# A change to a kernel

A Trainium2 kernel in raw Bass. Each change is traced through the code before it is run; then its result is given, and at the end why.

## The inputs

From the reference program:

~~~python
kernel_name = 'mk_gnn_preln_d4_gnn_r16_2e2a41'
~~~

The reference program's inputs, by name, type and shape:

~~~text
x: float32 [625, 768]
src: int32 [10000]
dst: int32 [10000]
edge_type_3: int32 [10000]
node_type_3: int32 [625]
L0_gnn_W1: float32 [768, 2048]
L0_gnn_a1_src: float32 [4, 512]
L0_gnn_a1_dst: float32 [4, 512]
L0_gnn_b1: float32 [2048]
L0_gnn_W2: float32 [2048, 768]
L0_gnn_a2_src: float32 [1, 768]
L0_gnn_a2_dst: float32 [1, 768]
L0_gnn_b2: float32 [768]
L1_gnn_W1: float32 [768, 2048]
L1_gnn_att_src1: float32 [4, 512]
L1_gnn_att_dst1: float32 [4, 512]
L1_gnn_b1: float32 [2048]
L1_gnn_W2: float32 [2048, 768]
L1_gnn_att_src2: float32 [1, 768]
L1_gnn_att_dst2: float32 [1, 768]
L1_gnn_b2: float32 [768]
L2_gnn_node_emb: float32 [3, 128]
L2_gnn_w_rel1: float32 [3, 896, 896]
L2_gnn_w_root1: float32 [896, 896]
L2_gnn_b1: float32 [896]
L2_gnn_w_rel2: float32 [3, 896, 768]
L2_gnn_w_root2: float32 [896, 768]
L2_gnn_b2: float32 [768]
L2_gnn_w_rel3: float32 [3, 768, 768]
L2_gnn_w_root3: float32 [768, 768]
L2_gnn_b3: float32 [768]
L3_gnn_W1: float32 [768, 768]
L3_gnn_a_src1: float32 [8, 96]
L3_gnn_a_dst1: float32 [8, 96]
L3_gnn_b1: float32 [768]
L3_gnn_W2: float32 [768, 768]
L3_gnn_a_src2: float32 [1, 768]
L3_gnn_a_dst2: float32 [1, 768]
L3_gnn_b2: float32 [768]
~~~

## The kernel

This version passes the check below. Parts that the changes do not touch are left out, as marked.

~~~python
import numpy as np
import concourse.bass as bass
from concourse import mybir
from contextlib import ExitStack
F32, F32R, F16, BF16 = mybir.dt.float32, mybir.dt.float32r, mybir.dt.float16, mybir.dt.bfloat16
U16, I32 = mybir.dt.uint16, mybir.dt.int32
ALU, ACT, AX = mybir.AluOpType, mybir.ActivationFunctionType, mybir.AxisListType
N, D, E, R, TD = 625, 768, 10000, 3, 128
NT = 5
P = N // NT
NP = 628
HC = NP // 2
ET = E // P
EG = 4
NG = ET // EG
BANK = 512
BANKS = 8
# ... lines 18 to 20 left out
SLOPE, EPS, ABSENT, FLOOR = 0.2, 1e-5, -1e37, -1e30
PASSES = ((0, 0), (0, 1), (1, 0))
GAT_HEADS = {0: (4, 512), 1: (4, 512), 3: (8, 96)}
# ... lines 24 to 26 left out
class Signals:
    def __init__(self, sems, known):
        self.sems, self.known, self.counts, self.seen = sems, known, dict.fromkeys(sems, 0), {}
    def up(self, name, *key, by=1):
        self.counts[name] += by
        self.seen[key] = (name, self.counts[name])
        return self.sems[name], by
    def same(self, key, *other):
        self.seen[other] = self.seen[key]
    def at(self, *key):
        name, value = self.known.get(key, (next(iter(self.sems)), 1))
        return self.sems[name], value
def groups(w):
    return ((0, 4, 256), (4, 1, 256)) if w <= 256 else ((0, 2, BANK), (2, 2, BANK), (4, 1, BANK))
def tick(l, h, t):
# ... lines 42 to 45 left out
    if t + 1 < NT:
        yield ("mask_rows", l, h, t + 1)
    if 1 <= t <= NT:
# ... lines 49 to 59 stand in the diff
        for t in range(heads * NT + 3):
            h, d = t // NT, t % NT
            if h < heads:
# ... lines 63 to 69 left out
            if h > 1 and d == 2:
                yield ("elu_sum", l, h - 2, 0)
            if 0 < t <= heads * NT:
                yield ("softmax", l, (t - 1) // NT, (t - 1) % NT)
# ... lines 74 to 80 stand in the diff
                yield ("aggregate", l, h - 1, 0)
            if h > 1 and d == 0:
                yield ("aggregate_rest", l, h - 2, 0)
            if h > 1 and d == 1:
                yield ("elu", l, h - 2, 0)
# ... lines 86 to 148 stand in the diff
        if l == 1 and t == 5:
            yield ("split", ("relation", 1, 0, 0, 384), 0)
# ... lines 151 to 181 left out
def steps():
# ... lines 183 to 190 left out
    yield from gat_steps(0)
    yield from gat_steps(1)
    yield from rgcn_steps()
# ... lines 194 to 211 stand in the diff
            f0 = RGCN_CHUNKS[i][c][0]
            out[s] = [(I[f"rel_{i}"][r, 128 * k:128 * k + 128, f0:f0 + w], 128, w) for k in range(RGCN_IN[i])]
        if s[0] == "combine":
            _, i, c, f = s
            f0 = RGCN_CHUNKS[i][c][0] + 128 * f
            out[s] = [(I[f"root_{i}"][128 * k:128 * k + 128, f0:f0 + 128], 128, 128) for k in range(RGCN_IN[i])]
# ... lines 218 to 234 stand in the diff
            for n in range(len(W)):
                size = 256 if n < wide else WMAX
# ... lines 237 to 244 left out
        def staged(n):
            _, rows, w = W[n]
            return stage[:rows, stage_col[n]:stage_col[n] + w]
        def pair(n, part, w=None):
            _, rows, width = W[n]
            return pairs[:rows, part, pair_col[n]:pair_col[n] + (w or width)]
        def split_limit(s):
            if s[0] == "split":
# ... lines 253 to 258 stand in the diff
                    return used
            else:
                return 0
            return next((n for n in range(used, len(W)) if (pair_before[n] or 0) >= used), len(W))
        names = ["psum_filled", "psum_free_dve", "psum_free_act", "weights_used", "weights_hi",
# ... lines 264 to 270 stand in the diff
        names += [f"x_first{d}" for d in range(NT)]
        dmas = ([f"weight_in{i}" for i in range(LOADS)] + [f"x_in{i}" for i in range(2)]
# ... lines 273 to 275 left out
        sems = {n: ctx.enter_context(nc.semaphore(n)) for n in names + dmas}
        G = Signals(sems, known)
        up, at = G.up, G.at
        base = -(-nc.sbuf_base // 32) * 32
        def sb(name, shape, dt, off):
            off = -(-off // 32) * 32
            return nc.alloc_sbuf_tensor_at(name, shape, dt, offset=base + off)
# ... lines 283 to 286 left out
        og = o1 + 9 * tile_b
        def sg(name, shape, dt, size):
            nonlocal og
            t = sb(name, shape, dt, og)
            og += -(-size // 32) * 32
            return t
        Hg = sg("Hg", [P, NT, 2, 1024], F32R, NT * 2 * 1024 * 4)
        AT = sg("AT", [P, NT, 2, NP], F32R, NT * 2 * NP * 4)
        oprob = og
# ... lines 296 to 302 stand in the diff
        rden = sg("rden", [P, NT], F32, 32)
        asp = sg("asp", [P, 2, 8, NT], F32, 2 * 8 * NT * 4)
# ... lines 305 to 311 stand in the diff
        ol = o1 + 7 * tile_b
        MT = sb("MT", [P, R, NT, 2, NP], F32R, ol); ol += R * NT * 2 * NP * 4
        Hl = sb("Hl", [P, NT, R, 2, WMAX], F32R, ol); ol += NT * R * 2 * WMAX * 4
# ... lines 315 to 334 left out
        first = sc("first", [NG, 2, NT], F32, 8 * NT)
# ... lines 336 to 352 left out
        oa = -(-max(og, ol) // 32) * 32
        def sa(name, shape, dt, size):
            nonlocal oa
            t = sb(name, shape, dt, oa)
            oa += -(-size // 32) * 32
            return t
# ... lines 359 to 367 stand in the diff
        hn = sa("hn", [P, D], F32, D * 4)
        ident = sa("ident", [128, 128], F32, 512)
        b1t = sa("b1t", [128, 16], F32, 64)
# ... lines 371 to 385 left out
        x_scr = nc.dram_tensor("x_scratch", [3, N, D], F32).ap()
# ... lines 387 to 389 left out
        fill_of, place, user = {}, [], {}
        def slot(q):
            s0 = place[q] * BANK
            return ps[:, s0:min(s0 + 2 * BANK, BANKS * BANK)]
        def halves(q, rows, n=HC):
            return slot(q).rearrange("p (c n) -> p c n", c=2)[:rows, :, :n]
        def pitched(q):
            return slot(q)[:P, :NT * 128].rearrange("p (j c) -> p j c", j=NT)[:, :, :P]
        def h2(ap):
            return ap.rearrange("p (c n) -> p c n", c=2)
# ... lines 400 to 416 left out
        def row_dest(s, s0, n, part, w):
            if s[0] == "project":
                c0 = s[2] * w % 1024
                return Hg[:, s0:s0 + n, part, c0:c0 + w]
# ... lines 421 to 428 stand in the diff
            return XB if l == 3 and h % 2 else AT
        gat_projects = [s for s in STEPS if s[0] in ("project", "project2")]
# ... lines 431 to 435 left out
        def last_piece(s):
            _, l, h = s
            heads = GAT_HEADS[l][0]
# ... lines 439 to 441 left out
        heads_order = {s[1:]: i for i, s in enumerate(x for x in STEPS if x[0] == "scores")}
        soft_order = {s[1:]: i for i, s in enumerate(x for x in STEPS if x[0] == "softmax")}
        agg_order = {s[1:]: i for i, s in enumerate(x for x in STEPS if x[0] == "aggregate")}
        agg_list = list(agg_order)
# ... lines 446 to 453 left out
        xr = {k: i for i, k in enumerate(xr_keys)}
        combine_order = {s: i for i, s in enumerate(x for x in STEPS if x[0] == "combine")}
        combine_list = list(combine_order)
        def agg_key(l, h, f):
            return (l, h, f) if l < 3 else (l, h)
# ... lines 459 to 463 left out
        block = ctx.enter_context(nc.Block())
        @block.tensor
# ... lines 466 to 475 stand in the diff
                for last_user in sorted({user[b] for b in mine if b in user}):
                    pe.wait_ge(*at("free", last_user))
                for b in mine:
                    user[b] = q
                return q
# ... lines 481 to 497 stand in the diff
                                if g == 0:
                                    if source_ready(s, k) != waited:
                                        waited = source_ready(s, k)
                                        pe.wait_ge(*at(*waited))
                                    pe.wait_ge(*at("weights lo", n))
# ... lines 503 to 509 left out
                                if g == len(gs) - 1 and k < block_k[-1]:
                                    last.then_inc(*up("weights_used", "weights used", n))
# ... lines 512 to 517 stand in the diff
                elif kind == "spread":
                    q = acquire(*s)
                    pe.wait_ge(*at("scores col", *s[1:]))
# ... lines 521 to 534 left out
                elif kind in ("aggregate", "aggregate_rest"):
                    _, l, h, f = s
# ... lines 537 to 551 left out
                elif kind == "output":
                    _, l, d = s
# ... lines 554 to 610 left out
                elif kind == "combine":
                    _, i, c, f = s
                    q = acquire(*s)
                    src = source(("relation", i))
# ... lines 615 to 636 left out
                elif kind == "combine_rows":
                    c = s[1]
                    gs = groups(384)
                    qs = []
                    src = source(("relation", 3))
# ... lines 642 to 701 left out
        def _(pool):
            split = [0]
# ... lines 704 to 769 left out
        def _(act):
            A = nc.scalar.activation
            split = [0]
# ... lines 773 to 781 left out
            def load_x(i):
# ... lines 783 to 788 left out
                src = (x_scr[2] if key[:2] == ("output", 3) else
# ... lines 790 to 798 left out
            def load_vectors(i):
                s = gat_projects[i]
                if i >= 2:
                    act.wait_ge(*at("vectors read", i - 2))
                w = s[3]
                for v, name in enumerate(("a1", "a2")[s[0] == "project2"] + x for x in ("src", "dst")):
                    src = I[f"{name}_{s[1]}"][s[2] * w:s[2] * w + w]
                    act.dma_start(ab[:, i % 2, v, :w], src.partition_broadcast(P)).then_inc(
                        *up(f"att_vec{i % 2}", "vectors in", i, v, by=16))
            def store_x(i, ap, dst):
                act.dma_start(dst, ap).then_inc(*up(f"x_out{i % 2}", "x stored", i, by=16))
            def norm_rows(n, x_ap):
# ... lines 811 to 813 left out
                if l:
                    act.wait_ge(*at("filled", "norm_T", *norm_list[n - 1]))
                A(hn[:, :] if l else h_first[:, d], x_ap, ACT.Relu, bias=nb[:, b, :], scale=rstd[:, b, :]).then_inc(
                    *up("norm_rows", "norm rows", *norm_list[n]))
            def row_hi(s, w):
                for g, (s0, ns, pitch) in enumerate(groups(w)):
                    act.wait_ge(*at("filled", "rows", s, g))
# ... lines 821 to 833 stand in the diff
                    *up("log_counts", "log counts", again, d))
            def transposed_hi(s, dest, name):
                d = s[-1]
                act.wait_ge(*at("filled", *s))
                A(dest[:P, 0:NT, 0, P * d:P * d + P], pitched(fill_of[s]), ACT.Copy).then_inc(
                    *up("att_hi", name + " hi", *s[1:]))
            act.dma_start(b1t[:, :16], I["b1_0"]).then_inc(*up("bias_in", "b1 in", 0, by=16))
# ... lines 841 to 843 left out
            for s in STEPS:
                kind = s[0]
                split_hi(split_limit(s))
                if kind == "load_x":
                    i = xr[s]
                    norm_rows(s[1], x_first[:, s[1]])
                    G.same(("norm rows", 0, s[1]), "x read", i)
                    if s[1] == NT - 1:
                        load_vectors(0)
                        load_vectors(1)
                elif kind == "count":
                    d = s[1]
                    q = fill_of[s]
                    act.wait_ge(*at("filled", *s))
# ... lines 858 to 870 left out
                elif kind == "norm_T":
                    l, d = s[1:]
                    X = XA if l == 2 else XB
                    act.wait_ge(*at("filled", *s))
                    A(X[:, 0:6, 0, P * d:P * d + P].rearrange("p (b k) c -> p b k c", b=2),
                      halves(fill_of[s], 128, 3 * P).rearrange("p b (k c) -> p b k c", k=3), ACT.Copy).then_inc(
                        *up("input_hi", "input hi", l, d))
                elif kind == "rows":
                    s = s[1]
                    kind = s[0]
                    row_hi(s, s[-1])
                    if kind != "relation":
                        i = gat_projects.index(s)
# ... lines 884 to 890 stand in the diff
                elif kind == "scores":
                    l, h = s[1:]
                    n = heads_order[s[1:]]
                    act.wait_ge(*at("filled", "spread", l, h))
# ... lines 895 to 897 left out
                    for i, scale in enumerate((1.0, SLOPE)):
                        A(asb[:, i, :N].rearrange("p (j c) -> p j c", j=NT), pitched(fill_of["spread", l, h]), ACT.Copy,
                          scale=scale).then_inc(*up("score_rows", "scores", n, i))
                    G.same(("scores", n, 1), "score rows", l, h)
                    G.same(("scores", n, 1), "free", fill_of["spread", l, h])
                    if h == GAT_HEADS[l][0]:
                        act.wait_ge(*at("x2 lo", *agg_key(*[k for k in agg_list if k[0] == l][-1])))
                        act.dma_start(b2b[:, :], I[f"b2_{l}"].partition_broadcast(P)).then_inc(
                            *up("bias2_in", "b2 in", l, by=16))
                        load_x(xr["output", l, 0])
                elif kind == "softmax":
# ... lines 909 to 915 stand in the diff
                elif kind == "attention_T":
                    l, h, d = s[1:]
                    if d == 0:
                        if l == 3 and h < 2:
                            act.wait_ge(*at("filled", "rows", ("project", 3, 1, 384), 2))
                        elif l == 3:
                            act.wait_ge(*at("filled", "aggregate", l, h - 2, 0))
# ... lines 923 to 926 left out
                    if (l, h, d) == (1, 4, NT - 1):
                        act.dma_start(nti[:, :], I["node_type"].partition_broadcast(R)).then_inc(
                            *up("small_in", "types in", by=16))
                        act.dma_start(emf[:, :], I["emb"]).then_inc(*up("small_in", "emb in", by=16))
                elif kind == "mean_T":
                    transposed_hi(s, MT[:, s[1]], "mean")
                elif kind == "elu":
                    l, h, f = s[1:]
# ... lines 935 to 948 stand in the diff
                    m = 128 if l < 3 else 96
                    act.wait_ge(*at("elu sum", n))
                    X, xi = x2_place(l, h, f)
                    A(X[:m, xi, 0, :], rl[:m, n % 2, :], ACT.Copy).then_inc(*up("x2_hi", "x2 hi", n))
# ... lines 953 to 974 left out
                elif kind == "combine":
                    _, i, c, f = s
# ... lines 977 to 997 left out
                elif kind == "graph_again":
                    act.wait_ge(*at("filled", "combine_tile", 1, NT - 1))
                    act.wait_ge(*at("graph out", NT - 2))
                    act.wait_ge(*at("graph out", NT - 1))
                    act.dma_start(cg_in[:, :, :], cn_scr.rearrange("(t p) n -> p t n", p=P)).then_inc(
                        *up("graph_in", "graph in", by=16))
                    act.dma_start(b1t[:96, :8], I["b1_3"]).then_inc(*up("bias_in", "b1 in", 3, by=16))
                    load_vectors(len(gat_projects) - 5)
                    load_vectors(len(gat_projects) - 4)
                    for d in range(NT):
                        log_counts(True, d, cw_again)
            for b in range(2):
                act.wait_ge(*at("x stored", len(xr_keys) - 1 - b))
        @block.vector
        def _(dve):
            V = nc.vector
            last_tile = None
            junks = [0]
# ... lines 1016 to 1027 left out
            def finish_tile():
                nonlocal last_tile
                if last_tile is not None:
                    X, xi, m, b, hi, lo = last_tile
# ... lines 1032 to 1066 left out
            def mean_rows(r):
                if r == 0:
                    V.memset(MT[:, :, :, :, N:NP].bitcast(F32), 0.0).then_inc(*up("mean_step", "MT pad"))
                    dve.wait_ge(*at("counts in"))
                for d in range(NT):
                    if r:
# ... lines 1073 to 1079 stand in the diff
                    if d >= 2:
                        dve.wait_ge(*at("mask", True, d - 2))
                    V.tensor_scalar(cw_again[:, d % 2, :N], cg_in[:, d, :N], 1.0, None, ALU.max).then_inc(
# ... lines 1083 to 1091 stand in the diff
                    dve.wait_ge(*at("x in", i))
                    stats(s[1], x_first[:, s[1]])
                elif kind == "norm_T":
                    l, d = s[1:]
                    X = XA if l == 2 else XB
# ... lines 1097 to 1103 left out
                elif kind == "bounds":
                    n = iter(range(30))
                    def step(instruction):
# ... lines 1107 to 1110 left out
                    V.tensor_copy(iota16[:, :], iota32[:, :]).then_inc(*up("count_step", "iota16"))
# ... lines 1112 to 1126 left out
                    V.tensor_copy(edgef[:, :, :], edge32[:, :, :]).then_inc(*up("count_step", "edges float"))
# ... lines 1128 to 1149 left out
                elif kind == "count":
# ... lines 1151 to 1170 left out
                    if d == NT - 1:
# ... lines 1172 to 1176 left out
                        V.reciprocal(cnt1[:, :, :], cnt1[:, :, :]).then_inc(*up("count_step", "degree inverse"))
# ... lines 1178 to 1180 left out
                elif kind == "rows":
                    s = s[1]
                    kind = s[0]
# ... lines 1184 to 1205 stand in the diff
                                    j = junks[0]
                                    junks[0] += 1
                                    if j >= 2:
                                        dve.wait_ge(*at("dot", j - 2))
                                    V.tensor_tensor_reduce(
                                        out=junk[:, j % 2, :pw], in0=rows[:, t, c0:c0 + pw],
# ... lines 1212 to 1224 stand in the diff
                    hb = n % 2
                    heads = GAT_HEADS[l][0]
                    dve.wait_ge(*at("dots", last_piece(s)))
                    if n >= 2:
                        dve.wait_ge(*at("filled", "spread", *list(heads_order)[n - 2]))
                    if h == heads:
                        V.tensor_tensor(asq[:, :, :], asp[:, :, 0, :], asp[:, :, 1, :], ALU.add).then_inc(
# ... lines 1232 to 1247 left out
                elif kind == "mask_rows":
                    l, h, d = s[1:]
                    n = soft_order[s[1:]]
                    dve.wait_ge(*at("score rows", l, h))
                    dve.wait_ge(*at("target scores", l, h))
                    if n >= NT:
# ... lines 1254 to 1276 stand in the diff
                elif kind == "mean_T":
                    transposed_lo(s, MT[:, s[1]], "mean")
                elif kind == "elu":
                    l, h, f = s[1:]
                    n = agg_order[s[1:]]
# ... lines 1282 to 1304 stand in the diff
                    i = xr[s]
                    q = fill_of[s]
                    dve.wait_ge(*at("x and bias", i))
                    dve.wait_ge(*at("filled", *s))
                    if d >= 2:
                        dve.wait_ge(*at("x stored", i - 2))
# ... lines 1311 to 1341 left out
                elif kind == "combine":
                    _, i, c, f = s
# ... lines 1344 to 1346 left out
                    bcol = col + (7 if i == 2 else 0)
# ... lines 1348 to 1365 left out
                    dve.wait_ge(*at("filled", "combine_tile", c, d))
# ... lines 1367 to 1388 left out
                    dve.wait_ge(*at("filled", "combine_tile", 1, NT - 1))
# ... lines 1390 to 1393 left out
def describe(nc, inputs):
    arrays = {}
    for name, a in inputs.items():
        arrays[name] = nc.dram_tensor(f"in_{name}", a.shape, mybir.dt.from_np(a.dtype), kind="ExternalInput").ap()
    return arrays, nc.dram_tensor("out_x", (N, D), F32, kind="ExternalOutput").ap()
# ... lines 1399 to 1408 left out
        rows = 128 if l < 3 else 96
# ... lines 1410 to 1419 left out
def kernel(**inputs):
# ... lines 1421 to 1424 left out
    for _ in range(2):
        nc = bacc.Bacc("TRN2", target_bir_lowering=False, num_devices=1, dynamic_dma_scratch_size=SCRATCH)
        I, out = describe(nc, arrays)
# ... lines 1428 to 1430 left out
~~~

## The check

Each version is built for the chip and then run in the instruction-level simulator with its race detector on. The run must end, and the outputs must be finite and agree with the reference within bounds. A version can fail by a data race, a semaphore race, a deadlock, NaN or inf, wrong values, a read of memory that it has not written, or a refusal by the build. The simulator fills memory that was never written with NaN and refuses most reads of bytes that still belong to an earlier tile. The race detector takes semaphore waits and drains, with what follows from them, as order. Queue order serves between TensorE's matmuls and transposes, except in the row-tile case below; on another engine it does not order a compute instruction's write after an earlier compute instruction's read, whatever the distance. It also counts as data races, when nothing orders them, two engines on one PSUM bank and 32-partition quadrant, reads included; two matmuls from different row tiles of one tiling mode into one bank and quadrant; and two Pool instructions in which different Q7 cores both read or both write the same 16 partitions, the cores being counted from each operand's start partition. A wait on an engine's compute instruction covers its earlier compute instructions. Most reads of SBUF or PSUM bytes last written under another tensor's name are refused, padding included.

## Change 1, to the kernel above

~~~diff
--- before.py
+++ after.py
@@ -49,11 +49,96 @@
         yield ("softmax", l, h, t - 1)
     if 3 <= t < NT + 3:
         yield ("attention_T", l, h, t - 3)
+def rows_of(s):
+    yield ("rows", s)
+    yield ("dots", s)
+def wide_heads(l):
+    heads = 4
+    def chunk(h, i):
+        return ("project", l, 2 * h + i, 256)
+    def scored(h, d):
+        yield ("mask_rows", l, h, d)
+        yield ("score_rows", l, h, d)
+        if d:
+            yield ("softmax", l, h, d - 1)
+    yield chunk(0, 0)
+    yield ("split", chunk(0, 0), 6)
+    yield from rows_of(chunk(0, 0))
+    yield chunk(0, 1)
+    yield ("split", chunk(0, 1), 6)
+    yield from rows_of(chunk(0, 1))
+    for h in range(-1, heads):
+        n = h + 1
+        if h < 2:
+            first, k1 = chunk(h + 2, 0), (2, 4, 6)
+        elif h == 2:
+            first, k1 = ("project2", l, 0, 256), (2, 4, 6)
+        if h >= 0:
+            yield ("aggregate", l, h, 0)
+            if h < 3:
+                yield from rows_of(chunk(n, 1))
+                yield ("split", chunk(n, 1), 6)
+            yield ("aggregate", l, h, 1)
+            yield ("elu", l, h, 0)
+            if n < heads:
+                yield from (("spread", l, n), ("scores", l, n))
+            yield ("elu_sum", l, h, 0)
+            yield ("aggregate", l, h, 2)
+            yield from (("elu_high", l, h, 0), ("elu", l, h, 1))
+            if n < heads:
+                yield from scored(n, 0)
+            yield from (("elu_sum", l, h, 1), ("elu_high", l, h, 1))
+            yield ("aggregate", l, h, 3)
+            yield ("elu", l, h, 2)
+            if n < heads:
+                yield from scored(n, 1)
+            yield from (("elu_sum", l, h, 2), ("elu_high", l, h, 2))
+        if n == heads:
+            yield from (("elu", l, h, 3), ("elu_sum", l, h, 3), ("elu_high", l, h, 3))
+            break
+        yield ("part", first, 0, 4)
+        if h < 0:
+            yield from (("spread", l, n), ("scores", l, n))
+            yield from scored(n, 0)
+            yield from scored(n, 1)
+        else:
+            yield ("elu", l, h, 3)
+        yield from scored(n, 2)
+        if h >= 0:
+            yield from (("elu_sum", l, h, 3), ("elu_high", l, h, 3))
+        yield ("split", first, k1[0])
+        yield from scored(n, 3)
+        yield ("split", first, k1[1])
+        yield ("part", first, 4, 6)
+        yield from scored(n, 4)
+        yield ("split", first, k1[2])
+        yield ("softmax", l, n, 4)
+        if h < 2:
+            second = chunk(h + 2, 1)
+            yield first
+            yield ("rows", first)
+        else:
+            second = first
+        for d in range(3):
+            yield ("attention_T", l, n, d)
+        k = 0 if h < 2 else 6
+        yield ("part", second, k, k + 2)
+        yield ("attention_T", l, n, 3)
+        yield ("attention_T", l, n, 4)
+        if h < 2:
+            yield ("dots", first)
+            yield second
+        else:
+            yield ("split", second, 8)
+            yield ("part", second, 8, 10)
+            yield ("split", second, 10)
+            yield ("part", second, 10, 12)
+            yield ("split", second, 12)
 def gat_steps(l):
     heads, dh = GAT_HEADS[l]
     if l == 3:
         yield ("project", l, 0, 384)
-        yield ("rows", ("project", l, 0, 384))
+        yield from rows_of(("project", l, 0, 384))
         yield from (("spread", l, 0), ("scores", l, 0), ("mask_rows", l, 0, 0))
         yield ("project", l, 1, 384)
         yield ("split", ("project", l, 1, 384), 1)
@@ -74,7 +159,7 @@
             if h > 1 and d == 2:
                 yield ("elu_high", l, h - 2, 0)
             if t == 2:
-                yield ("rows", ("project", l, 1, 384))
+                yield from rows_of(("project", l, 1, 384))
             if t >= 3:
                 yield ("attention_T", l, (t - 3) // NT, (t - 3) % NT)
             if h and d == 4:
@@ -86,63 +171,11 @@
         h = heads - 1
         yield from (("aggregate", l, h, 0), ("aggregate_rest", l, h, 0), ("elu", l, h, 0), ("elu_sum", l, h, 0), ("elu_high", l, h, 0))
     else:
-        for h in range(heads + 1):
-            new = [("project", l, 2 * h + i, 256) for i in range(2)]
-            old = h - 1
-            if h < heads and h != 1:
-                yield new[0]
-            if h > 1:
-                yield from (("elu_sum", l, h - 2, 3), ("elu_high", l, h - 2, 3))
-            if 1 < h < heads:
-                yield ("split", new[0], 1)
-            if h:
-                yield ("softmax", l, old, 4)
-            if h < heads and h != 1:
-                yield ("rows", new[0])
-            if h:
-                for d in range(3, NT):
-                    yield ("attention_T", l, old, d)
-            if h < heads:
-                yield new[1]
-                if h == 0:
-                    yield ("project", l, 2, 256)
-                yield ("rows", new[1])
-            for f in range(4):
-                if h and f != 1:
-                    yield ("aggregate", l, old, f)
-                if h and f == 0:
-                    yield ("aggregate", l, old, 1)
-                if h < heads:
-                    if f == 0:
-                        yield from (("spread", l, h), ("scores", l, h))
-                        if h:
-                            yield ("elu", l, old, 0)
-                        yield ("mask_rows", l, h, 0)
-                    else:
-                        yield from (("score_rows", l, h, f), ("mask_rows", l, h, f + 1))
-                if h and f:
-                    yield ("elu_sum", l, old, f - 1)
-                if h < heads and f:
-                    yield ("softmax", l, h, f - 1)
-                if h and f:
-                    yield ("elu_high", l, old, f - 1)
-                if h and (f or h == heads):
-                    yield ("elu", l, old, f)
-                if h == 0 and f == 3:
-                    yield ("rows", ("project", l, 2, 256))
-                if 0 < h < heads - 1 and f == 1:
-                    yield ("split", ("project", l, 2 * h + 2, 256), 0)
-                if h < heads and f == 0:
-                    yield from (("score_rows", l, h, 0), ("mask_rows", l, h, 1))
-            if h < heads:
-                yield ("attention_T", l, h, 0)
-                yield ("attention_T", l, h, 1)
-                yield from (("score_rows", l, h, 4), ("softmax", l, h, 3), ("attention_T", l, h, 2))
-        yield from (("elu_sum", l, heads - 1, 3), ("elu_high", l, heads - 1, 3))
+        yield from wide_heads(l)
     h = heads
     for c in range(3):
         yield ("project2", l, c, 256)
-        yield ("rows", ("project2", l, c, 256))
+        yield from rows_of(("project2", l, c, 256))
     yield from (("spread", l, h), ("scores", l, h))
     for t in range(NT + 3):
         yield from tick(l, h, t)
@@ -194,18 +227,23 @@
     yield ("graph_again",)
     yield from gat_steps(3)
 def weight_tiles(I):
-    out = {}
+    out, begun = {}, {}
     for l, (heads, dh) in GAT_HEADS.items():
         w1, w2 = I[f"W1_{l}"], I[f"W2_{l}"]
         rows = 128 if l < 3 else 96
-        for s in gat_steps(l):
+        for step in gat_steps(l):
+            s, part = (step[1], step[2:]) if step[0] == "part" else (step, None)
             if s[0] == "project":
                 c, w = s[2:]
-                out[s] = [(w1[128 * k:128 * k + 128, c * w:c * w + w], 128, w) for k in range(6)]
+                tiles = [(w1[128 * k:128 * k + 128, c * w:c * w + w], 128, w) for k in range(6)]
             if s[0] == "project2":
                 c, w = s[2:]
-                out[s] = [(w2[rows * k:rows * k + rows, c * w:c * w + w], rows, w)
-                          for k in range(heads * dh // rows)]
+                tiles = [(w2[rows * k:rows * k + rows, c * w:c * w + w], rows, w)
+                         for k in range(heads * dh // rows)]
+            if s[0] in ("project", "project2"):
+                k0, k1 = part or (begun.get(s, 0), len(tiles))
+                out[step] = tiles[k0:k1]
+                begun[s] = k1
     for s in rgcn_steps():
         if s[0] == "relation":
             _, i, c, r, w = s
@@ -218,17 +256,20 @@
         if s[0] == "combine_rows":
             f0, w = RGCN_CHUNKS[3][s[1]]
             out[s] = [(I["root_3"][128 * k:128 * k + 128, f0:f0 + w], 128, w) for k in range(RGCN_IN[3])]
-    return out
+    return out, begun
 def build(nc, I, out, known):
     ctx = ExitStack()
     with ctx:
         STEPS = list(steps())
-        tiles_of = weight_tiles(I)
-        first_tile, W = {}, []
+        tiles_of, _ = weight_tiles(I)
+        first_tile, W, begun, wend = {}, [], {}, {}
         for s in STEPS:
-            first_tile[s] = len(W)
+            whole = s[1] if s[0] == "part" else s
+            first_tile.setdefault(whole, len(W))
             W += tiles_of.get(s, [])
-        wend = {s: first_tile[s] + len(tiles_of.get(s, [])) for s in STEPS}
+            wend[s] = len(W)
+            if s[0] == "part":
+                begun[whole] = s[3]
         def ring(columns):
             wide = next(first_tile[s] for s in STEPS if s[0] == "relation")
             at_col, before = [], []
@@ -253,6 +294,8 @@
                 used = first_tile[s[1]] + s[2]
             elif s[0] in ("combine", "combine_rows"):
                 used = wend[s]
+            elif s[0] == "rows" and s[1][0] == "project" and s[1][1] < 3:
+                return 0
             elif s[0] == "rows":
                 used = wend[s[1]]
                 if s[1] == ("project2", 1, 2, 256):
@@ -264,7 +307,7 @@
                  "weights_lo", "hi_ready", "lo_ready", "rows_used", "norm_stats", "norm_rows",
                  "norm_scale", "input_hi", "input_lo", "scores_step", "score_rows",
                  "leaky_rows", "masked", "exp_ready", "prob_step", "prob_ready", "x_bias", "att_hi",
-                 "att_lo", "elu_step", "elu_relu", "elu_exp", "x2_hi", "x2_lo", "dve_step", "count_step",
+                 "att_lo", "elu_step", "elu_exp", "x2_hi", "x2_lo", "dve_step", "count_step",
                  "bounds_step", "bounds", "count_rows", "edge_sums", "graph", "pool_const", "pool_step",
                  "x_added", "embed", "embed_hi", "mean_step", "log_counts", "log_mask"]
         names += [f"onehot{i}" for i in range(EG)] + [f"onehot_used{i}" for i in range(EG)]
@@ -296,7 +339,6 @@
         prob = sg("prob", [P, NT, NP], F32, NT * NP * 4)
         lnc = sg("lnc", [P, NT, NP], F32, NT * NP * 4)
         asb = sg("asb", [P, 2, NP], F32, 2 * NP * 4)
-        b2b = sg("b2b", [P, D], F32, D * 4)
         ab = sg("ab", [P, 2, 2, WMAX], F32, 4 * WMAX * 4)
         mx = sg("mx", [P, NT], F32, 32)
         den = sg("den", [P, NT], F32, 32)
@@ -305,7 +347,8 @@
         asq = sg("asq", [P, 2, NT], F32, 2 * NT * 4)
         ad8 = sg("ad8", [P, 2, NT], F32, 2 * NT * 4)
         asad = sg("asad", [P, 2, 2, NT], F32, 4 * NT * 4)
-        full = sg("full", [P, 4, 256], F32, 4096)
+        b2b = sb("b2b", [P, D], F32, og)
+        full = sg("full", [P, NT, 256], F32, NT * 1024)
         junk = sg("junk", [P, 2, WMAX], BF16, 4 * WMAX)
         cg_in = sb("cg_in", [P, NT, NP], U16, oprob)
         cw_again = sb("cw_again", [P, 2, NP], F32, oprob + NT * NP * 2)
@@ -359,9 +402,9 @@
         stage = sa("stage", [128, STAGED], F32, STAGED * 4)
         pairs = sa("pairs", [128, 2, SPLIT], F32R, 2 * SPLIT * 4)
         ort = oa
-        mn = sa("mn", [128, NP], F32, NP * 4)
+        mn = sa("mn", [128, 2, NP], F32, 2 * NP * 4)
         rl = sa("rl", [128, 2, NP], F32, 2 * NP * 4)
-        oa += 2 * NP * 4
+        oa += NP * 4
         xl = sb("xl", [P, 2, D], F32, ort)
         xo = sb("xo", [P, 2, D], F32, ort + 2 * D * 4)
         assert 4 * D * 4 <= 5 * NP * 4
@@ -421,8 +464,8 @@
             if s[0] == "project2":
                 return Hg[:, s0:s0 + n, part, s[2] * w:s[2] * w + w]
             return Hl[:, s0:s0 + n, s[3], part, :w]
-        def copied(s, g):
-            return s[0] == "project" and s[-1] == 256 and g == 0
+        def copied(s):
+            return s[0] == "project" and s[-1] == 256
         def psum_rows(q, n, pitch, w):
             return slot(q)[:P, :n * pitch].rearrange("p (n c) -> p n c", n=n)[:, :, :w]
         def att_of(l, h):
@@ -466,10 +509,13 @@
         def _(pe):
             mm = nc.tensor.matmul
             end = [0]
+            held = set()
             def acquire(*key, banks=2):
                 q = len(place)
                 fill_of[key] = q
-                start = end[0] if end[0] + banks <= BANKS else 0
+                start = end[0]
+                while start + banks > BANKS or held & set(range(start, start + banks)):
+                    start = start + 1 if start < BANKS else 0
                 end[0] = start + banks
                 place.append(start)
                 mine = range(start, start + banks)
@@ -481,17 +527,22 @@
             pe.wait_ge(*at("ident",))
             for s in STEPS:
                 kind = s[0]
-                if kind in ("project", "project2", "relation"):
+                if kind in ("project", "project2", "relation", "part"):
+                    k_from, k_to = s[2:] if kind == "part" else (begun.get(s, 0), None)
+                    if kind == "part":
+                        s = s[1]
                     w = s[-1]
                     src = source(s)
                     gs = groups(w)
-                    qs = []
+                    qs = [fill_of["rows", s, g] for g in range(len(gs))] if k_from else []
                     waited = None
-                    for k0 in range(0, len(src), 2):
+                    for k0 in range(k_from, k_to or len(src), 2):
                         block_k = range(k0, min(k0 + 2, len(src)))
                         for g, (s0, ns, pitch) in enumerate(gs):
                             if k0 == 0:
                                 qs.append(acquire("rows", s, g, banks=-(-ns * pitch // BANK)))
+                                if s[0] == "project2" and s[1] < 3 and s[2] == 0:
+                                    held.update(range(place[qs[g]], place[qs[g]] - (-ns * pitch // BANK)))
                             for k in block_k:
                                 X, xi, rows = src[k]
                                 n = first_tile[s] + k
@@ -512,6 +563,7 @@
                             if block_k[-1] == len(src) - 1:
                                 last.then_inc(*up("psum_filled", "filled", "rows", s, g))
                         if block_k[-1] == len(src) - 1:
+                            held.clear()
                             G.same(("filled", "rows", s, len(gs) - 1), "weights used", n)
                         else:
                             last.then_inc(*up("weights_used", "weights used", n))
@@ -821,13 +873,15 @@
                     q = fill_of["rows", s, g]
                     A(row_dest(s, s0, ns, 0, w), psum_rows(q, ns, pitch, w), ACT.Copy).then_inc(
                         *up("hi_ready", "rows hi", s, g))
-                    if copied(s, g):
+                    if copied(s):
                         i = narrow_projects.index(s)
-                        if i:
+                        if i and g == 0:
                             act.wait_ge(*at("full read", i - 1))
-                        A(full[:, :, :], psum_rows(q, ns, pitch, w), ACT.Copy).then_inc(
-                            *up("hi_ready", "rows full", s))
-                        G.same(("rows full", s), "free", q)
+                        if s[1] and s[2] == g == 0:
+                            act.wait_ge(*at("x and bias", xr["output", s[1] - 1, NT - 1]))
+                        A(full[:, s0:s0 + ns, :], psum_rows(q, ns, pitch, w), ACT.Copy).then_inc(
+                            *up("hi_ready", "rows full", s, g))
+                        G.same(("rows full", s, g), "free", q)
             def log_counts(again, d, whole):
                 act.wait_ge(*at("at least one", again, d))
                 A(whole[:, d % 2, :N], whole[:, d % 2, :N], ACT.Ln).then_inc(
@@ -884,7 +938,7 @@
                         if i + 2 < len(gat_projects) and (gat_projects[i + 2][1] < 3 or s[1] == 3):
                             load_vectors(i + 2)
                         if kind == "project2" and s[2] == 0 and s[1] < 3:
-                            act.wait_ge(*at("elu relu", agg_order[s[1], GAT_HEADS[s[1]][0] - 1, 3]))
+                            act.wait_ge(*at("elu sum", agg_order[s[1], GAT_HEADS[s[1]][0] - 1, 3]))
                             bias = I[f"b1_{s[1] + 1}"]
                             act.dma_start(b1t[:, :bias.shape[1]], bias).then_inc(
                                 *up("bias_in", "b1 in", s[1] + 1, by=16))
@@ -909,7 +963,7 @@
                     l, h, d = s[1:]
                     n = soft_order[s[1:]]
                     act.wait_ge(*at("masked", n))
-                    A(prob[:, d, :N], prob[:, d, :N], ACT.Exp, bias=mx[:, d:d + 1], scale=-1.0,
+                    A(prob[:, d, :N + 1], prob[:, d, :N + 1], ACT.Exp, bias=mx[:, d:d + 1], scale=-1.0,
                       accum_out=den[:, d:d + 1]).then_inc(*up("exp_ready", "exp", n))
                     if h == GAT_HEADS[l][0]:
                         G.same(("exp", n), "rows ready", "attention_T", l, h, d)
@@ -935,14 +989,17 @@
                     n = agg_order[s[1:]]
                     m = 128 if l < 3 else 96
                     q = fill_of[("aggregate", *s[1:])]
-                    act.wait_ge(*at("elu min", n))
                     bcol = 4 * h + f if l < 3 else h
+                    act.wait_ge(*at("b1 in", l))
+                    act.wait_ge(*at("filled", "aggregate", *s[1:]))
                     if n >= 2:
-                        act.wait_ge(*at("x2 lo", *agg_key(*agg_list[n - 2])))
-                    A(h2(rl[:m, n % 2, :]), halves(q, m), ACT.Relu, bias=b1t[:m, bcol:bcol + 1]).then_inc(
-                        *up("elu_relu", "elu relu", n))
-                    G.same(("elu relu", n), "free", q)
-                    A(mn[:m, :], mn[:m, :], ACT.Exp).then_inc(*up("elu_exp", "elu exp", n))
+                        act.wait_ge(*at("elu sum", n - 2))
+                    if (h, f) == (0, 0) and l:
+                        for b in range(2):
+                            act.wait_ge(*at("x stored", xr[("output", 0, NT - 1) if l == 1 else
+                                                           ("row_part", 1, NT - 1)] - b))
+                    A(h2(mn[:m, n % 2, :]), halves(q, m), ACT.Exp, bias=b1t[:m, bcol:bcol + 1]).then_inc(
+                        *up("elu_exp", "elu exp", n))
                 elif kind == "elu_high":
                     l, h, f = s[1:]
                     n = agg_order[s[1:]]
@@ -1073,7 +1130,12 @@
                         dve.wait_ge(*at("filled", "mean_T", r - 1, d))
                     V.tensor_scalar(mean[:, d, :], cr_in[:, d, N * r:N * r + N], inv[:, d, r:r + 1], None,
                                     ALU.mult).then_inc(*up("mean_step", "rows ready", "mean_T", r, d))
+            def score_pads(again):
+                V.memset(asb[:, :, N:NP], 0.0).then_inc(*up("graph", "score pad", again))
+                V.memset(lnc[:, :, N:NP], FLOOR).then_inc(*up("graph", "mask pad", again))
+                dve.wait_ge(*at("mask pad", again))
             def mask_again():
+                score_pads(True)
                 for d in range(NT):
                     V.tensor_scalar(lnc[:, d, :N], cg_in[:, d, :N], 0.0, ABSENT, ALU.is_equal, ALU.mult).then_inc(
                         *up("graph", "absent", True, d))
@@ -1083,9 +1145,11 @@
                         *up("graph", "at least one", True, d))
             V.memset(cn[:, :, N:NP], 0).then_inc(*up("graph", "cn pad"))
             V.memset(AT[:, :, :, N:NP].bitcast(F32), 0.0).then_inc(*up("graph", "AT pad"))
+            score_pads(False)
             for s in STEPS:
                 kind = s[0]
-                if kind not in ("mask_rows", "score_rows", "softmax", "attention_T", "aggregate", "elu", "elu_high", "combine"):
+                if kind not in ("mask_rows", "score_rows", "softmax", "attention_T", "aggregate", "elu", "elu_high", "combine", "part",
+                                "split"):
                     finish_tile()
                 if kind == "load_x":
                     i = xr[s]
@@ -1184,22 +1248,26 @@
                     w = s[-1]
                     if kind == "relation" and s[1:3] == (1, 0) and s[3]:
                         mean_rows(s[3])
-                    if kind != "relation":
-                        i = gat_projects.index(s)
-                        dve.wait_ge(*at("vectors in", i, 1))
                     for g, (s0, ns, pitch) in enumerate(groups(w)):
                         q = fill_of["rows", s, g]
                         rows = psum_rows(q, ns, pitch, w)
-                        if kind != "relation" and copied(s, g):
-                            dve.wait_ge(*at("rows full", s))
-                            rows = full[:, :, :]
+                        if copied(s):
+                            dve.wait_ge(*at("rows full", s, g))
+                            rows = full[:, s0:s0 + ns, :]
                         else:
                             dve.wait_ge(*at("rows hi", s, g))
                         last = minus_hi(row_dest(s, s0, ns, 1, w), rows, row_dest(s, s0, ns, 0, w))
                         last.then_inc(*up("lo_ready", "rows lo", s, g))
                         if kind == "relation":
                             G.same(("rows lo", s, g), "free", q)
-                            continue
+                elif kind == "dots":
+                    s = s[1]
+                    w = s[-1]
+                    i = gat_projects.index(s)
+                    dve.wait_ge(*at("vectors in", i, 1))
+                    for g, (s0, ns, pitch) in enumerate(groups(w)):
+                        q = fill_of["rows", s, g]
+                        rows = full[:, s0:s0 + ns, :] if copied(s) else psum_rows(q, ns, pitch, w)
                         for t in range(ns):
                             for part, c0, pw in pieces(s):
                                 for v in range(2):
@@ -1212,13 +1280,12 @@
                                         in1=ab[:, i % 2, v, c0:c0 + pw], scale=1.0, scalar=0.0, op0=ALU.mult,
                                         op1=ALU.add, accum_out=asp[:, v, part, s0 + t:s0 + t + 1]).then_inc(
                                         *up("rows_used", "dot", j))
-                        if copied(s, g):
+                        if copied(s):
                             G.same(("dot", junks[0] - 1), "full read", narrow_projects.index(s))
                         else:
                             G.same(("dot", junks[0] - 1), "free", q)
-                    if kind != "relation":
-                        G.same(("dot", junks[0] - 1), "vectors read", i)
-                        G.same(("dot", junks[0] - 1), "dots", s)
+                    G.same(("dot", junks[0] - 1), "vectors read", i)
+                    G.same(("dot", junks[0] - 1), "dots", s)
                 elif kind == "spread":
                     l, h = s[1:]
                     n = heads_order[s[1:]]
@@ -1254,23 +1321,20 @@
                         dve.wait_ge(*at("filled", "attention_T", *list(soft_order)[n - NT]))
                     if h == d == 0:
                         dve.wait_ge(*at("mask", l == 3, NT - 1))
-                    V.scalar_tensor_tensor(out=prob[:, d, :N], in0=asb[:, 0, :N],
-                                           scalar=ad8[:, heads_order[l, h] % 2, d:d + 1], in1=asb[:, 1, :N],
+                    V.scalar_tensor_tensor(out=prob[:, d, :N + 1], in0=asb[:, 0, :N + 1],
+                                           scalar=ad8[:, heads_order[l, h] % 2, d:d + 1], in1=asb[:, 1, :N + 1],
                                            op0=ALU.add, op1=ALU.max).then_inc(*up("leaky_rows", "leaky rows", n))
                 elif kind == "score_rows":
                     l, h, d = s[1:]
                     n = soft_order[s[1:]]
                     dve.wait_ge(*at("leaky rows", n))
-                    V.tensor_tensor_reduce(out=prob[:, d, :N], in0=prob[:, d, :N], in1=lnc[:, d, :N],
+                    V.tensor_tensor_reduce(out=prob[:, d, :N + 1], in0=prob[:, d, :N + 1], in1=lnc[:, d, :N + 1],
                                            scale=-1.0, scalar=-FLOOR, op0=ALU.add, op1=ALU.min,
                                            accum_out=mx[:, d:d + 1]).then_inc(*up("masked", "masked", n))
                 elif kind == "softmax":
                     l, h, d = s[1:]
                     n = soft_order[s[1:]]
                     dve.wait_ge(*at("exp", n))
-                    V.tensor_scalar(den[:, d:d + 1], den[:, d:d + 1], 1e-16, None, ALU.add).then_inc(
-                        *up("prob_step", "mass floor", n))
-                    dve.wait_ge(*at("mass floor", n))
                     V.reciprocal(rden[:, d:d + 1], den[:, d:d + 1]).then_inc(*up("prob_step", "rden", n))
                 elif kind == "attention_T":
                     transposed_lo(s, att_of(*s[1:3]), "att")
@@ -1282,23 +1346,21 @@
                     m = 128 if l < 3 else 96
                     q = fill_of[("aggregate", *s[1:])]
                     bcol = 4 * h + f if l < 3 else h
-                    dve.wait_ge(*at("b1 in", l))
-                    dve.wait_ge(*at("filled", "aggregate", *s[1:]))
-                    if n:
-                        dve.wait_ge(*at("elu sum", n - 1))
-                    if (h, f) == (0, 0) and l:
-                        for b in range(2):
-                            dve.wait_ge(*at("x stored", xr[("output", 0, NT - 1) if l == 1 else
-                                                           ("row_part", 1, NT - 1)] - b))
-                    V.tensor_scalar(h2(mn[:m, :]), halves(q, m), b1t[:m, bcol:bcol + 1], 0.0, ALU.add,
-                                    ALU.min).then_inc(*up("elu_step", "elu min", n))
+                    dve.wait_ge(*at("elu exp", n))
+                    V.tensor_scalar(mn[:m, n % 2, :], mn[:m, n % 2, :], 1.0, -1.0, ALU.min, ALU.add).then_inc(
+                        *up("elu_step", "elu min", n))
                 elif kind == "elu_sum":
                     l, h, f = s[1:]
                     n = agg_order[s[1:]]
                     m = 128 if l < 3 else 96
-                    dve.wait_ge(*at("elu exp", n))
-                    V.scalar_tensor_tensor(out=rl[:m, n % 2, :], in0=mn[:m, :], scalar=-1.0, in1=rl[:m, n % 2, :],
-                                           op0=ALU.add, op1=ALU.add).then_inc(*up("elu_step", "elu sum", n))
+                    q = fill_of[("aggregate", *s[1:])]
+                    bcol = 4 * h + f if l < 3 else h
+                    dve.wait_ge(*at("b1 in", l))
+                    dve.wait_ge(*at("elu min", n))
+                    V.scalar_tensor_tensor(out=h2(rl[:m, n % 2, :]), in0=halves(q, m), scalar=b1t[:m, bcol:bcol + 1],
+                                           in1=h2(mn[:m, n % 2, :]), op0=ALU.add, op1=ALU.max).then_inc(
+                        *up("elu_step", "elu sum", n))
+                    G.same(("elu sum", n), "free", q)
                     last_tile = (*x2_place(l, h, f), m, n % 2, ("x2 hi", n), ("x2 lo", *agg_key(l, h, f)))
                 elif kind == "output":
                     l, d = s[1:]
~~~

### Trace

1. Hunks in order.
 - `rows_of` and `wide_heads`: new step order, with `("dots", s)` split from `("rows", s)` and projects cut into `("part", s, k0, k1)`.
 - `gat_steps`: layer 3 and project2 use `rows_of`.
 - `weight_tiles`, `begun`, `first_tile`, `wend`: tile lists by part.
 - `split_limit`: rows of projects in layers below 3 return 0.
 - Names: `elu_relu` is removed.
 - `b2b` shares the bytes of `full`, which becomes [P, 5, 256].
 - `mn` gets two slots.
 - `copied` covers both groups.
 - `acquire` skips `held` banks, and the PE handles parts.
 - `row_hi` copies both groups to `full`.
 - ACT: b1 reload wait, Exp over N+1 columns, elu from PSUM.
 - DVE: `score_pads`, rows and dots apart, N+1 columns, no mass floor, new elu_min and elu_sum.

2. Tile contiguity: `n = first_tile[s] + k` needs a project's tiles adjacent in W. `first` gives 0..3 and 4..5, then `yield first` gives `tiles[6:6]`, empty. `second` gives 0..1, then 2..5. project2 c=0 gives 0-4, 4-6, 6-8, 8-10, 10-12, then 12..15. No other weight user stands between them. Is "filled" for `first` lost because its final range(6, 6) is empty? No: part 4-6 has `block_k[-1] == 5 == len(src) - 1` and increments there.

3. PSUM banks: groups(256) takes 2 + 1 banks. While `second` is open, two attention_T fills take 4, making 7, plus at most one bank lost to a wrap, so 8. No open group is overwritten. For project2, `place - (-4*256 // 512)` is place + 2, then place + 1 for the second group, so 3 banks are held and 5 remain. The loop goes 8 to 0 and finds two banks. `held.clear()` comes at k = 15. The suspicion closes.

4. `b2b` over `full`: b2b is 3072 bytes, full 5120. The DMA into b2b follows the wait on the layer's last "x2 lo", a DVE instruction after the last dots that read `full`. The next layer's first write of `full` waits on "x and bias" of the last output. The lines that read b2b are left out; nothing printed opposes this order.

5. Softmax pad: column N has score 0 and mask -1e30. After scale -1 it is about 1e30, and absent columns are 1e37. A row without edges has mx = 1e30, so the pad gives exp(0) = 1 and den = 1. A row with edges gets 0 from the pad. Removing the 1e-16 floor therefore leaves no zero division. Who writes the pads? `score_pads(False)` at the start and `score_pads(True)` in `mask_again`, under the same names. Whether count scratch covers them lies in left-out lines.

6. Elu: ACT writes exp(x+b) to mn[n%2] after "filled" and after "elu sum" n-2. DVE forms min(mn,1)-1, then max(x+b, mn), which is elu. Can DVE overwrite rl[n%2] while tile n-2 is still being read? `finish_tile` for n-2 runs before elu_sum n-1, and "elu min" n is issued after that. The wait on "elu min" n covers it. The PSUM reads by ACT and DVE are ordered by "elu exp". mn and rl take 10048 of the 12560 reserved bytes, and ACT's "x stored" waits cover the xo bytes under them.

7. Rows and dots apart. First trip, l = 0, h = -1, n = 0: `first` = chunk(1,0). The steps are `yield first`, `("rows", first)`, attention_T(0,0,0), (0,0,1), (0,0,2), a part of `second`, attention_T 3 and 4, and only then `("dots", first)`.
 gat_projects is chunk(0,0), chunk(0,1), chunk(1,0), chunk(1,1), chunk(2,0) and so on, so `first` has i = 2.

8. What does ACT do at `("rows", first)`? After `row_hi` it runs `if i + 2 < len(gat_projects) and (gat_projects[i + 2][1] < 3 ...): load_vectors(i + 2)`. Here 4 is in range and the layer is 0, so `load_vectors(4)` runs. It begins `if i >= 2: act.wait_ge(*at("vectors read", i - 2))`, a wait for "vectors read" 2.
 That key is now set only in the dots branch: `G.same(("dot", junks[0] - 1), "vectors read", i)`. The dots of chunk(0,0) and chunk(0,1) have raised `rows_used` by their own counts; the threshold is the last dot of chunk(1,0), and only dots raise that semaphore. ACT therefore stands until DVE has run `("dots", chunk(1,0))`.

9. Can DVE reach it? DVE first runs the rows lo of `first` (its "rows full" copies are already issued by ACT), then `transposed_lo(s, att_of(...), "att")` for d = 0. Its body is left out, but it makes the low part by subtracting the high part, which ACT writes in `transposed_hi` with `up("att_hi", name + " hi", ...)`. So it must wait for "att hi" of (0,0,0). ACT issues that instruction at the attention_T step, after `load_vectors(4)` in its own stream.
 ACT waits for a DVE dot, and DVE waits for an ACT transpose copy behind that wait. The Trainium skill's architecture page says each engine has its own instruction stream and synchronises only by semaphores, so nothing on ACT can pass its blocked wait.

10. Does an earlier vector load avoid this? `load_vectors(0)` and `(1)` are at load_x; chunk(0,0) and chunk(0,1) load 2 and 3, each with dots right after rows. Those pass. The fifth load is the first with attention_T between. The middle trip h = 0 has the same shape with chunk(2,0), i = 4, `load_vectors(6)`. On h = 2, `first` is project2, whose `rows_of` keeps the pair together.

11. Forecast: arithmetic, banks and buffer reuse close as far as printed. The cycle of steps 8 and 9 is met on every schedule in layer 0, before any output. It rests on the one unseen wait inside `transposed_lo`, which the subtraction demands. A hang is expected first.

Verdict before the run: it deadlocks (chance of passing: 10 in 100).

### Result

The version deadlocked.

~~~text
DeadlockException: Deadlock detected!
simulate(): machine quiescent with 22 timeline(s) still parked — deadlock:
  core 0 I-12099: parked on SemWait { wait: SyncWait { sync_type: semaphore, id: 105, ant_name: Some("weights_lo"), wait_mode: sem_ge_imm, wait_value: Some(26), wait_reg: None }, receive_overhead_ns: 0 }
  core 0 I-13115: parked on SemWait { wait: SyncWait { sync_type: semaphore, id: 104, ant_name: Some("weights_hi"), wait_mode: sem_ge_imm, wait_value: Some(26), wait_reg: None }, receive_overhead_ns: 35 }
  core 0 I-14525: parked on SemWait { wait: SyncWait { sync_type: semaphore, id: 108, ant_name: Some("rows_used"), wait_mode: sem_ge_imm, wait_value: Some(30), wait_reg: None }, receive_overhead_ns: 4 }
[cut]
~~~

## Trying a fix

Steps 8 and 9 found this. I-14525's `rows_used` 30 is three ten-dot chunks: "vectors read" 2. I-12099's `weights_lo` 26 and I-13115's `weights_hi` 26 likely queue behind ACT; the rest is cut. `load_vectors(i + 2)` belongs at `dots`; DVE's `split` must again finish tiles.

~~~diff
--- before.py
+++ after.py
@@ -936,6 +936,4 @@
                     if kind != "relation":
                         i = gat_projects.index(s)
-                        if i + 2 < len(gat_projects) and (gat_projects[i + 2][1] < 3 or s[1] == 3):
-                            load_vectors(i + 2)
                         if kind == "project2" and s[2] == 0 and s[1] < 3:
                             act.wait_ge(*at("elu sum", agg_order[s[1], GAT_HEADS[s[1]][0] - 1, 3]))
@@ -943,4 +941,8 @@
                             act.dma_start(b1t[:, :bias.shape[1]], bias).then_inc(
                                 *up("bias_in", "b1 in", s[1] + 1, by=16))
+                elif kind == "dots":
+                    i = gat_projects.index(s[1])
+                    if i + 2 < len(gat_projects) and (gat_projects[i + 2][1] < 3 or s[1][1] == 3):
+                        load_vectors(i + 2)
                 elif kind == "scores":
                     l, h = s[1:]
@@ -1149,6 +1151,5 @@
             for s in STEPS:
                 kind = s[0]
-                if kind not in ("mask_rows", "score_rows", "softmax", "attention_T", "aggregate", "elu", "elu_high", "combine", "part",
-                                "split"):
+                if kind not in ("mask_rows", "score_rows", "softmax", "attention_T", "aggregate", "elu", "elu_high", "combine", "part"):
                     finish_tile()
                 if kind == "load_x":
~~~

ACT now reaches the attention copies before waiting for those dots, and each load still precedes its use by two chunks. Finishing at `split` likely prevents a second hang: `part` 10 to 12 of `project2` needs head 2's last low tile, otherwise pending until `elu_sum` of head 3, unless `transposed_lo` finishes it. Unseen scratch overlap with the score pads, and PSUM or ring pressure, remain the risks. Chance of passing: 64 in 100.

The patched version passed the check.

The pass confirms that moving `load_vectors(i + 2)` to `dots` removes the printed deadlock; the patched version was not run on a chip. The patch cures the fault. The `split` hunk was not tested alone, and its need is a guess resting on left-out `source_ready` and `transposed_lo`. It gives up the change's delay of `finish_tile` past `split` steps. The ten dots rest on left-out `pieces`.

## Why change 1 failed

The deciding rule is in the code: each stream stops at its wait, and two such waits close a cycle. Before the change the dots stood inside the DVE's `rows` step, ahead of the transposes, so the ACT wait in the same step was always met. The architecture page gives each engine its own stream synchronised by semaphores, so a chip would hang too (not run).

The trace in hindsight. The forecast was right, and steps 7 to 9 decided it. The DVE wait that step 11 left open is not among the printed lines; step 9 rested on the left-out body of `transposed_lo`. The score 0 of step 5 holds for the pad of `asb`; after `mask_rows` column N of `prob` holds max(ad8, 0), which 1e30 absorbs.

The trace did not examine the tile that `finish_tile` leaves pending before `("part", second, 10, 12)`. The patched version finishes it at `split`. Whether the failing version would have hung there rests on left-out lines and was not run.

To carry over. When a step is split and its second half moved later, list every wait on what that half signals, and check that no engine meets such a wait before work which the half's own engine needs first. Work that is flushed lazily by a later step needs the same check.
